# A change to a kernel

A Trainium2 kernel in Tile for eight cores. Each change is traced through the code before it is run; then its result is given, and at the end why.

## The inputs

From the reference program:

~~~python
kernel_name = 'mk_xattn_ffn_d1_seqx_r4_c97a85'
~~~

The reference program's inputs, by name, type and shape, before any split over the cores:

~~~text
x: bfloat16 [8, 512, 256]
ctx_1024: bfloat16 [8, 512, 256]
L0_xattn_w_igate: bfloat16 [4, 768]
L0_xattn_b_igate: bfloat16 [4]
L0_xattn_w_fgate: bfloat16 [4, 768]
L0_xattn_b_fgate: bfloat16 [4]
L0_xattn_ln_weight: bfloat16 [256]
L0_ffn_w_gate: bfloat16 [768, 256]
L0_ffn_w_up: bfloat16 [768, 256]
L0_ffn_w_down: bfloat16 [256, 768]
~~~

## The kernel

This version passes the check below.

~~~python
import math
import ml_dtypes
import numpy as np
import concourse.bass as bass
from concourse import mybir
from concourse.libnrt import CoreAddress
from concourse.replica_groups import get_dma_mask_from_physical, logical_to_physical_core_id
ALL = ("core_a", "core_b", "hbm")
GROUPS = [list(range(8))]
NEG = -1.0e30
def input_shard_spec():
    return {
        "x": (ALL, None, None),
        "ctx_1024": (ALL, None, None),
        "L0_ffn_w_gate": (ALL, None),
        "L0_ffn_w_up": (ALL, None),
        "L0_ffn_w_down": (ALL, None),
    }
def _consts():
    eye = np.eye(128, dtype=np.float32)
    tri = np.triu(np.ones((128, 128), np.float32))
    cf = np.concatenate([eye, tri, np.ones((128, 128), np.float32)], axis=1)
    mask = np.where(tri > 0, 0.0, NEG).astype(np.float32)
    cb = np.concatenate([eye, mask], axis=1).astype(ml_dtypes.bfloat16)
    c4 = np.zeros((4, 4 * 128 + 2 * 128 + 2 * 128 + 4 * 128 + 128 + 4), np.float32)
    o = 0
    for h in range(4):
        c4[h, o + h * 128:o + (h + 1) * 128] = -1.0
    o += 512
    for p in range(2):
        c4[2 * p, o + p * 128:o + p * 128 + 64] = -1.0
        c4[2 * p + 1, o + p * 128 + 64:o + p * 128 + 128] = -1.0
        c4[:, o + 256 + p * 128:o + 256 + (p + 1) * 128] = -c4[:, o + p * 128:o + (p + 1) * 128]
    o += 512
    for h in range(4):
        c4[h, o + h * 128:o + (h + 1) * 128] = 1.0
    o += 512
    c4[:, o:o + 128] = -1.0
    o += 128
    c4[:, o:o + 4] = np.eye(4, dtype=np.float32)
    return cf, cb, c4
def kernel(tc, ins, outs):
    nc = tc.nc
    dt = mybir.dt
    f32, bf, i16, u16 = dt.float32, dt.bfloat16, dt.int16, dt.uint16
    OP, AF, AX = mybir.AluOpType, mybir.ActivationFunctionType, mybir.AxisListType
    V, S, G, T = nc.vector, nc.scalar, nc.gpsimd, nc.tensor
    x, ctx = ins["x"], ins["ctx_1024"]
    out = outs[0]
    cf_np, cb_np, c4_np = _consts()
    cf_d = nc.inline_tensor(cf_np, name="const_f32")
    cb_d = nc.inline_tensor(cb_np, name="const_bf16")
    c4_d = nc.inline_tensor(c4_np, name="const_rows")
    pid = nc.sync.partition_id()
    with tc.sbuf_pool(name="sb", bufs=1) as sb, tc.psum_pool(name="ps", bufs=1) as ps, \
            tc.sbuf_pool(name="wk", bufs=2) as wk:
        def tile(shape, dtype, name, pool=sb, **kw):
            return pool.tile(shape, dtype, name=name, **kw)
        def psA(shape, dtype=f32, name="psa"):
            return ps.tile(shape, dtype, name=name, tag="A", bufs=2)
        def psB(shape, dtype=f32, name="psb"):
            return ps.tile(shape, dtype, name=name, tag="B", bufs=2)
        def psC(shape, dtype=f32, name="psc"):
            return ps.tile(shape, dtype, name=name, tag="C", bufs=1)
        def psY(shape, dtype=f32, name="psy"):
            return ps.tile(shape, dtype, name=name, tag="Y", bufs=1)
        def psH(shape, dtype=f32, name="psh"):
            return ps.tile(shape, dtype, name=name, tag="H", bufs=2)
        S.preload_act_table_set("natural_log_exp_and_others")
        xb = tile([128, 4, 256], bf, "xb")
        cx = tile([128, 4, 256], bf, "cx")
        cfs = tile([128, 384], f32, "cfs")
        cbs = tile([128, 256], bf, "cbs")
        c4s = tile([4, c4_np.shape[1]], f32, "c4s")
        x_v = x[0].rearrange("(c p) d -> p c d", p=128)
        c_v = ctx[0].rearrange("(c p) d -> p c d", p=128)
        nc.sync.dma_start(out=xb[:], in_=x_v)
        nc.scalar.dma_start(out=cx[:], in_=c_v)
        nc.gpsimd.dma_start(out=cbs[:], in_=cb_d[:])
        nc.sync.dma_start(out=cfs[:], in_=cf_d[:])
        nc.scalar.dma_start(out=c4s[:], in_=c4_d[:])
        wif = tile([8, 768], bf, "wif")
        nc.gpsimd.dma_start(out=wif[0:4, :], in_=ins["L0_xattn_w_igate"][:, :])
        nc.gpsimd.dma_start(out=wif[4:8, :], in_=ins["L0_xattn_w_fgate"][:, :])
        brow = tile([1, 8], bf, "brow")
        nc.sync.dma_start(out=brow[:, 0:4], in_=ins["L0_xattn_b_igate"][:].unsqueeze(0))
        nc.sync.dma_start(out=brow[:, 4:8], in_=ins["L0_xattn_b_fgate"][:].unsqueeze(0))
        lnw = tile([128, 256], bf, "lnw")
        nc.scalar.dma_start(out=lnw[:], in_=ins["L0_xattn_ln_weight"][:].unsqueeze(0).to_broadcast([128, 256]))
        wgu = tile([96, 2, 256], bf, "wgu")
        nc.sync.dma_start(out=wgu[:, 0, :], in_=ins["L0_ffn_w_gate"][:, :])
        nc.scalar.dma_start(out=wgu[:, 1, :], in_=ins["L0_ffn_w_up"][:, :])
        wd = tile([32, 768], bf, "wd")
        nc.sync.dma_start(out=wd[:], in_=ins["L0_ffn_w_down"][:, :])
        idf, tri, onef = cfs[:, 0:128], cfs[:, 128:256], cfs[:, 256:384]
        idb, maskb = cbs[:, 0:128], cbs[:, 128:256]
        negsel = c4s[:, 0:512].rearrange("k (h m) -> k h m", h=4)
        negselp = c4s[:, 512:768].rearrange("k (h m) -> k h m", h=2)
        selp = c4s[:, 768:1024].rearrange("k (h m) -> k h m", h=2)
        selc = c4s[:, 1024:1536]
        negone4 = c4s[:, 1536:1664]
        eye4 = c4s[:, 1664:1668]
        oneb = tile([1, 128], bf, "oneb")
        V.memset(oneb[:], 1.0)
        big4 = tile([4, 512], f32, "big4")
        G.memset(big4[:], -3.0e38)
        sbd = tile([128, 3, 2, 130], bf, "sbd")
        G.memset(sbd[:], 0.0)
        kTz = tile([128, 4, 512], bf, "kTz")
        G.memset(kTz[:], 0.0)
        cc = tile([128, 4], f32, "cc")
        V.memset(cc[:, 0:1], 1e-5)
        V.memset(cc[:, 1:2], math.log(8.0))
        V.memset(cc[:, 2:3], math.sqrt(64e-5) * 8e-6)
        st = tile([128, 4, 6], f32, "st")
        mv = tile([128, 4, 2], f32, "mv")
        for c in range(4):
            V.bn_stats(out=st[:, c, :], in_=xb[:, c, :])
        for c in range(4):
            V.bn_aggr(out=mv[:, c, :], in_=st[:, c, :])
        rstd = tile([128, 4], f32, "rstd")
        S.activation(rstd[:], mv[:, :, 1], AF.Ln, bias=cc[:, 0:1])
        S.activation(rstd[:], rstd[:], AF.Exp, scale=-0.5)
        q = tile([128, 4, 256], bf, "q")
        for c in range(4):
            V.tensor_scalar(q[:, c, :], xb[:, c, :], mv[:, c, 0:1], rstd[:, c:c + 1], OP.subtract, OP.mult)
        kps = psA([128, 2, 512], bf, "kps")
        for c in range(4):
            for k in range(2):
                T.transpose(kps[:, k, c * 128:(c + 1) * 128], cx[:, c, k * 128:(k + 1) * 128], idb)
        kT = tile([128, 2, 512], bf, "kT")
        S.copy(kT[:], kps[:])
        for k in range(2):
            for e in range(2):
                r = slice(e * 64, e * 64 + 64)
                G.tensor_copy(kTz[r, 2 * k + e, :], kT[r, k, :])
        wps = psA([128, 6, 8], bf, "wps")
        for k in range(6):
            T.transpose(wps[:, k, :], wif[:, k * 128:(k + 1) * 128], idb[0:8, 0:8])
        wT = tile([128, 6, 8], bf, "wT")
        V.tensor_copy(wT[:], wps[:])
        qps = psB([128, 2, 512], bf, "qps")
        for c in range(4):
            for k in range(2):
                T.transpose(qps[:, k, c * 128:(c + 1) * 128], q[:, c, k * 128:(k + 1) * 128], idb)
        qT = tile([128, 2, 512], bf, "qT")
        V.tensor_copy(qT[:, 0, :], qps[:, 0, :])
        S.copy(qT[:, 1, :], qps[:, 1, :])
        gp = psA([128, 4, 8], f32, "gp")
        for c in range(4):
            T.matmul(gp[:, c, :], lhsT=oneb[:], rhs=brow[:], start=(c == 0), stop=False)
        for c in range(4):
            cs = slice(c * 128, (c + 1) * 128)
            for k in range(4):
                T.matmul(gp[:, c, :], lhsT=kT[:, k % 2, cs], rhs=wT[:, 2 + k, :], start=False, stop=False)
        for c in range(4):
            cs = slice(c * 128, (c + 1) * 128)
            for k in range(2):
                T.matmul(gp[:, c, :], lhsT=qT[:, k, cs], rhs=wT[:, k, :], start=False, stop=(c == 3 and k == 1))
        ea = tile([128, 4, 4], f32, "ea")
        S.activation(ea[:], gp[:, :, 4:8], AF.Abs)
        S.activation(ea[:], ea[:], AF.Exp, scale=-1.0)
        S.activation(ea[:], ea[:], AF.Ln, bias=1.0)
        lf = tile([128, 4, 4], f32, "lf")
        V.tensor_scalar(lf[:], gp[:, :, 4:8], 0.0, None, OP.min)
        ig = tile([128, 4, 4], f32, "ig")
        V.tensor_copy(ig[:], gp[:, :, 0:4])
        V.tensor_tensor(lf[:], lf[:], ea[:], OP.subtract)
        pp = psA([128, 4, 4], f32, "pp")
        T.matmul(pp[:], lhsT=tri, rhs=lf[:].rearrange("p c h -> p (c h)"), start=True, stop=False)
        for c in range(3):
            for c2 in range(c + 1, 4):
                T.matmul(pp[:, c2, :], lhsT=onef, rhs=lf[:, c, :], start=False, stop=(c == 2))
        ac = tile([128, 4, 4], f32, "ac")
        V.tensor_tensor(ac[:], ig[:], pp[:], OP.subtract)
        pc = tile([128, 4, 4], f32, "pc")
        S.copy(pc[:], pp[:])
        ar_p = psA([4, 512], f32, "arp")
        for c in range(4):
            T.transpose(ar_p[:, c * 128:(c + 1) * 128], ac[:, c, :], idf)
        m = tile([4, 512], f32, "m")
        V.tensor_tensor_scan(m[:], ar_p[:], big4[:], -3.0e38, OP.max, OP.max)
        arow = tile([4, 512], f32, "arow")
        S.copy(arow[:], ar_p[:])
        mc_p = psA([128, 4, 4], f32, "mcp")
        for c in range(4):
            T.transpose(mc_p[:, c, :], m[:, c * 128:(c + 1) * 128], idf[0:4, 0:4])
        en = tile([128, 4, 4], f32, "en")
        V.tensor_tensor(en[:], pc[:], mc_p[:], OP.add)
        S.activation(en[:], en[:], AF.Exp, scale=-1.0, bias=cc[:, 1:2])
        rm = tile([4, 3, 4], f32, "rm")
        mr = m[:, 127:511:128]
        V.tensor_tensor(rm[:], mr.unsqueeze(2).to_broadcast([4, 3, 4]),
                        eye4.unsqueeze(1).to_broadcast([4, 3, 4]), OP.mult)
        rb = psA([128, 3, 4], f32, "rb")
        T.matmul(rb[:], lhsT=negone4, rhs=rm[:].rearrange("k i h -> k (i h)"), start=True, stop=True)
        wl = tile([128, 6, 4], f32, "wl")
        pairs = [(i, j) for i in range(1, 4) for j in range(i)]
        for i in range(1, 4):
            o = i * (i - 1) // 2
            V.tensor_tensor(wl[:, o:o + i, :], ac[:, 0:i, :],
                            rb[:, i - 1:i, :].to_broadcast([128, i, 4]), OP.add)
        S.activation(wl[:], wl[:], AF.Exp)
        kw = tile([128, 6, 4, 64], bf, "kw")
        for i in range(1, 4):
            o = i * (i - 1) // 2
            eng = V if i < 3 else G
            for j in range(i):
                eng.tensor_tensor(kw[:, o + j, :, :], cx[:, j, :].rearrange("p (h d) -> p h d", h=4),
                                  wl[:, o + j, :].unsqueeze(2).to_broadcast([128, 4, 64]), OP.mult)
        va = tile([128, 4, 4, 65], bf, "va")
        G.memset(va[:], 1.0)
        vm = tile([128, 16], f32, "vm")
        V.tensor_reduce(vm[:], cx[:].rearrange("p c (h d) -> p (c h) d", h=4), AX.X, OP.add)
        V.tensor_scalar(vm[:], vm[:], 1.0 / 64, None, OP.mult)
        vmv = vm[:].rearrange("p (c h) -> p c h", c=4)
        for c in range(4):
            G.tensor_tensor(va[:, c, :, 0:64], cx[:, c, :].rearrange("p (h d) -> p h d", h=4),
                            vmv[:, c, :].unsqueeze(2).to_broadcast([128, 4, 64]), OP.subtract)
        rt = tile([128, 2, 384], bf, "rt")
        for p in range(2):
            rp = psB([128, 384], f32, "rtp")
            T.matmul(rp[:], lhsT=negselp[:, p, :], rhs=m[:, 128:512], start=True, stop=False)
            T.matmul(rp[:].rearrange("p (i s) -> p i s", i=3), lhsT=selp[:, p, :],
                     rhs=mr.unsqueeze(2).to_broadcast([4, 3, 128]), start=False, stop=True)
            S.activation(rt[:, p, :], rp[:], AF.Exp)
        qs = tile([128, 2, 384], bf, "qs")
        V.tensor_tensor(qs[:], qT[:, :, 128:512], rt[:], OP.mult)
        for i in range(1, 4):
            sp = psA([128, 2, 130], f32, "sp")
            o = i * (i - 1) // 2
            for p in range(2):
                for j in range(i):
                    T.matmul(sp[:, p, :],
                             lhsT=kw[:, o + j, 2 * p:2 * p + 2, :].rearrange("p h d -> p (h d)"),
                             rhs=va[:, j, 2 * p:2 * p + 2, :].rearrange("p h d -> p (h d)"),
                             start=(p == 0 and j == 0), stop=(p == 1 and j == i - 1))
            S.copy(sbd[0:64, i - 1, :, 0:65], sp[0:64, :, 0:65])
            V.tensor_copy(sbd[64:128, i - 1, :, 65:130], sp[64:128, :, 65:130])
        sh = tile([128, 576], bf, "sh")
        def quant_w(w, nb, parts, nm):
            wv = w.rearrange("p (b e) -> p b e", e=32)
            am = tile([parts, nb], f32, "am" + nm)
            V.tensor_reduce(am[:], wv, AX.X, OP.max, apply_absolute_value=True)
            sc = tile([parts, nb], f32, "sc" + nm)
            V.tensor_scalar(sc[:], am[:], 1.0 / 7.0, 1e-12, OP.mult, OP.max)
            iv = tile([parts, nb], f32, "iv" + nm)
            V.reciprocal(iv[:], sc[:])
            qi = tile([parts, nb, 32], i16, "qi" + nm)
            V.tensor_tensor(qi[:], wv, iv[:].unsqueeze(2).to_broadcast([parts, nb, 32]), OP.mult)
            qb = tile([parts, nb, 32], bf, "qb" + nm)
            V.tensor_scalar(qb[:], qi[:], -8.0, 7.0, OP.max, OP.min)
            dq = tile([parts, nb, 32], bf, "dq" + nm)
            G.tensor_tensor(dq[:], qb[:], sc[:].unsqueeze(2).to_broadcast([parts, nb, 32]), OP.mult)
            return dq[:].rearrange("p b e -> p (b e)")
        dgu = quant_w(wgu[:].rearrange("p a b -> p (a b)"), 16, 96, "g")
        ddn = quant_w(wd[:], 24, 32, "d")
        gps = psA([128, 4, 96], bf, "gps")
        for a in range(4):
            T.transpose(gps[:, a, :], dgu[:, a * 128:(a + 1) * 128], idb[0:96, 0:96])
        S.copy(sh[:, 0:384], gps[:].rearrange("p a b -> p (a b)"))
        dps = psA([128, 6, 32], bf, "dps")
        ddv = ddn.rearrange("o (r c i) -> o c r i", r=8, c=6)
        ddt = tile([32, 6, 128], bf, "ddt")
        V.tensor_copy(ddt[:].rearrange("o c (r i) -> o c r i", r=8), ddv)
        for a in range(6):
            T.transpose(dps[:, a, :], ddt[:, a, :], idb[0:32, 0:32])
        S.copy(sh[:, 384:576], dps[:].rearrange("p a b -> p (a b)"))
        wall = tile([128, 8, 576], bf, "wall")
        with tc.collective(replica_groups=GROUPS, shared_outs=[wall[:]], sems=1) as col:
            inc = col.remote_dma_broadcast_einops(wall[:], sh[:], remote_sem=col.sems[0], repeat="R p c -> S p R c")
            col.wait_inc(col.sems[0], inc, acquire=[wall[:]])
        wgt = tile([128, 4, 6, 8, 16], bf, "wgt")
        wv_ = wall[:, :, 0:384].rearrange("p r (a c i) -> p a c r i", a=4, c=6)
        for a in range(4):
            for ic in range(6):
                G.tensor_copy(wgt[:, a, ic, :, :], wv_[:, a, ic, :, :])
        w1 = tile([128, 256], f32, "w1")
        V.tensor_scalar(w1[:], lnw[:], 1.0, None, OP.add)
        x1 = tile([128, 4, 256], f32, "x1")
        hT = [psH([128, 512], f32, f"hT{k}") for k in range(2)]
        hm = tile([128, 4], f32, "hm")
        for c in range(4):
            cs = slice(c * 128, (c + 1) * 128)
            lg = psB([128, 4, 128], f32, "lg")
            T.matmul(lg[:], lhsT=idb, rhs=maskb.unsqueeze(1).to_broadcast([128, 4, 128]), start=True, stop=False)
            for h in range(4):
                T.matmul(lg[:, h, :], lhsT=negsel[:, h, :], rhs=m[:, cs], start=False, stop=False)
            T.matmul(lg[:].rearrange("p h s -> p (h s)"), lhsT=arow[:, cs], rhs=selc, start=False, stop=True)
            qk = psC([128, 4, 128], f32, "qk")
            for h in range(4):
                T.matmul(qk[:, h, :], lhsT=kTz[:, h, cs], rhs=qT[:, h // 2, cs], start=(h == 0), stop=(h == 3))
            ex = tile([128, 4, 128], bf, "ex", wk)
            S.activation(ex[:], lg[:], AF.Exp)
            ct = tile([128, 4, 128], bf, "ct", wk)
            V.tensor_tensor(ct[:], ex[:], qk[:], OP.mult)
            y = psY([128, 4, 65], f32, "y")
            for h in range(4):
                T.matmul(y[:, h, :], lhsT=ct[:, h, :], rhs=va[:, c, h, :], start=(h == 0), stop=(c == 0 and h == 3))
            if c:
                for p in range(2):
                    T.matmul(y[:, 2 * p:2 * p + 2, :].rearrange("p h d -> p (h d)"),
                             lhsT=qs[:, p, (c - 1) * 128:c * 128], rhs=sbd[:, c - 1, p, :],
                             start=False, stop=(p == 1))
            ysq = tile([128, 4, 64], f32, "ysq", wk)
            S.activation(ysq[:], y[:, :, 0:64], AF.Square)
            nn = tile([128, 4], f32, "nn", wk)
            S.activation(nn[:], y[:, :, 64], AF.Abs)
            V.tensor_tensor(nn[:], nn[:], en[:, c, :], OP.max)
            S.activation(nn[:], nn[:], AF.Square, scale=math.sqrt(64e-5), bias=cc[:, 2:3])
            vs = tile([128, 4], f32, "vs", wk)
            V.tensor_reduce(vs[:], ysq[:], AX.X, OP.add)
            V.tensor_tensor(vs[:], vs[:], nn[:], OP.add)
            S.activation(vs[:], vs[:], AF.Ln, scale=1.0 / 64)
            S.activation(vs[:], vs[:], AF.Exp, scale=-0.5)
            yn = tile([128, 4, 64], f32, "yn", wk)
            V.tensor_tensor(yn[:], y[:, :, 0:64], vs[:].unsqueeze(2).to_broadcast([128, 4, 64]), OP.mult)
            ynf = yn[:].rearrange("p h d -> p (h d)")
            G.tensor_tensor(ynf, ynf, w1[:], OP.mult)
            G.tensor_tensor(x1[:, c, :], ynf, xb[:, c, :], OP.add)
            s2 = tile([128, 6], f32, "s2", wk)
            m2 = tile([128, 2], f32, "m2", wk)
            V.bn_stats(out=s2[:], in_=x1[:, c, :])
            V.bn_aggr(out=m2[:], in_=s2[:])
            r2 = tile([128, 1], f32, "r2", wk)
            S.activation(r2[:], m2[:, 1:2], AF.Ln, bias=cc[:, 0:1])
            S.activation(r2[:], r2[:], AF.Exp, scale=-0.5)
            hx = tile([128, 256], f32, "hx", wk)
            V.tensor_scalar(hx[:], x1[:, c, :], m2[:, 0:1], r2[:], OP.subtract, OP.mult)
            V.tensor_reduce(hm[:, c:c + 1], hx[:], AX.X, OP.max, apply_absolute_value=True)
            for k in range(2):
                T.transpose(hT[k][:, cs], hx[:, k * 128:(k + 1) * 128], idf)
        def gmax(parts, nm):
            loc = tile([128, 1], f32, "loc" + nm)
            V.tensor_reduce(loc[:], parts, AX.X, OP.max)
            tp = psA([1, 128], f32, "tp" + nm)
            T.transpose(tp[:], loc[:], idf)
            l1 = tile([1, 1], f32, "l1" + nm)
            V.tensor_reduce(l1[:], tp[:], AX.X, OP.max)
            ev = tile([1, 8], f32, "ev" + nm)
            with tc.collective(replica_groups=GROUPS, shared_outs=[ev[:]], sems=1) as col:
                inc = col.remote_dma_broadcast_einops(ev[:], l1[:], remote_sem=col.sems[0], repeat="R p c -> S p (R c)")
                col.wait_inc(col.sems[0], inc, acquire=[ev[:]])
            bp = psA([128, 8], f32, "bp" + nm)
            T.matmul(bp[:], lhsT=onef[0:1, :], rhs=ev[:], start=True, stop=True)
            g = tile([128, 1], f32, "g" + nm)
            V.tensor_reduce(g[:], bp[:], AX.X, OP.max)
            return g
        def scales(g, nm, fold=1.0, div=None):
            s_ = tile([128, 1], f32, "s" + nm)
            V.tensor_scalar(s_[:], g[:], 1.0 / 32767.0, 1e-12, OP.mult, OP.max)
            i_ = tile([128, 1], f32, "i" + nm)
            V.reciprocal(i_[:], s_[:])
            return s_, i_
        gx = gmax(hm[:], "x")
        sx, ix = scales(gx, "x")
        xi = tile([128, 2, 512], i16, "xi")
        xq = tile([128, 2, 512], bf, "xq")
        S.activation(xi[:, 0, :], hT[0][:], AF.Copy, scale=ix[:])
        V.tensor_scalar(xi[:, 1, :], hT[1][:], ix[:], None, OP.mult)
        for k in range(2):
            V.tensor_scalar(xq[:, k, :], xi[:, k, :], sx[:], None, OP.mult)
        gf = tile([128, 6, 512], f32, "gf")
        uf = tile([128, 6, 512], f32, "uf")
        gm = tile([128, 6], f32, "gm")
        um = tile([128, 6], f32, "um")
        ring = [psB, psB, psC, psY, psH, psH]
        n = 0
        for mat, dst, mx in ((0, gf, gm), (1, uf, um)):
            for ic in range(6):
                pt = ring[n % 6]([128, 512], f32, f"gu{mat}{ic}")
                n += 1
                for k in range(2):
                    T.matmul(pt[:], lhsT=wgt[:, mat * 2 + k, ic, :, :].rearrange("p r i -> p (r i)"), rhs=xq[:, k, :], start=(k == 0), stop=(k == 1))
                S.copy(dst[:, ic, :], pt[:])
                V.tensor_reduce(mx[:, ic:ic + 1], pt[:], AX.X, OP.max, apply_absolute_value=True)
        gg = gmax(gm[:], "g")
        sg, igv = scales(gg, "g")
        gu = gmax(um[:], "u")
        su, iuv = scales(gu, "u")
        hsg = tile([128, 1], f32, "hsg")
        V.tensor_scalar(hsg[:], sg[:], 0.5, None, OP.mult)
        gq = tile([128, 6, 512], i16, "gq")
        th = tile([128, 6, 512], f32, "th")
        sq = tile([128, 6, 512], u16, "sq")
        pf = tile([128, 6, 512], f32, "pf")
        uq = tile([128, 6, 512], i16, "uq")
        pm = tile([128, 6], f32, "pm")
        for ic in range(6):
            G.tensor_scalar(gq[:, ic, :], gf[:, ic, :], igv[:], 1.0, OP.mult, OP.mult)
            S.activation(th[:, ic, :], gq[:, ic, :], AF.Tanh, scale=hsg[:])
            V.tensor_scalar(sq[:, ic, :], th[:, ic, :], 32768.0, 32768.0, OP.mult, OP.add)
            V.tensor_tensor(pf[:, ic, :], gq[:, ic, :], sq[:, ic, :], OP.mult)
            V.tensor_reduce(pm[:, ic:ic + 1], pf[:, ic, :], AX.X, OP.max, apply_absolute_value=True)
            S.activation(uq[:, ic, :], uf[:, ic, :], AF.Copy, scale=iuv[:])
        gp_ = gmax(pm[:], "p")
        f1 = tile([128, 1], f32, "f1")
        V.tensor_scalar(f1[:], sg[:], 1.0 / 65536.0, None, OP.mult)
        gpr = tile([128, 1], f32, "gpr")
        V.tensor_tensor(gpr[:], gp_[:], f1[:], OP.mult)
        sp_, ip_ = scales(gpr, "p")
        cp = tile([128, 1], f32, "cp")
        V.tensor_tensor(cp[:], ip_[:], f1[:], OP.mult)
        pq = tile([128, 6, 512], i16, "pq")
        of = tile([128, 6, 512], f32, "of")
        om = tile([128, 6], f32, "om")
        for ic in range(6):
            S.activation(pq[:, ic, :], pf[:, ic, :], AF.Copy, scale=cp[:])
            V.tensor_tensor(of[:, ic, :], pq[:, ic, :], uq[:, ic, :], OP.mult)
            V.tensor_reduce(om[:, ic:ic + 1], of[:, ic, :], AX.X, OP.max, apply_absolute_value=True)
        go = gmax(om[:], "o")
        f2 = tile([128, 1], f32, "f2")
        V.tensor_tensor(f2[:], sp_[:], su[:], OP.mult)
        gor = tile([128, 1], f32, "gor")
        V.tensor_tensor(gor[:], go[:], f2[:], OP.mult)
        so, io = scales(gor, "o")
        co = tile([128, 1], f32, "co")
        V.tensor_tensor(co[:], io[:], f2[:], OP.mult)
        oi = tile([128, 6, 512], i16, "oi")
        oq = tile([128, 6, 512], bf, "oq")
        for ic in range(6):
            V.tensor_scalar(oi[:, ic, :], of[:, ic, :], co[:], None, OP.mult)
            S.activation(oq[:, ic, :], oi[:, ic, :], AF.Copy)
        ob = [tile([128, 256], bf, f"ob{c}") for c in range(4)]
        every = [tile([128, 8, 256], bf, f"every{c}") for c in range(4)]
        ring2 = [psB, psB, psC, psY]
        for c in range(4):
            pt = ring2[c]([128, 256], f32, f"dn{c}")
            for ic in range(6):
                T.matmul(pt[:], lhsT=oq[:, ic, c * 128:(c + 1) * 128],
                         rhs=wall[:, :, 384 + ic * 32:384 + (ic + 1) * 32],
                         start=(ic == 0), stop=(ic == 5))
            V.scalar_tensor_tensor(ob[c][:], pt[:], so[:], x1[:, c, :], OP.mult, OP.add)
        with tc.collective(replica_groups=GROUPS, shared_outs=[e[:] for e in every], sems=4) as col:
            for arm in tc.SwitchCoreId([mybir.EngineType.Pool], n=128):
                rank = arm.logical % 8
                base = arm.logical - rank
                root = logical_to_physical_core_id(base, 0)
                if rank:
                    peer = CoreAddress.from_physical(root)
                    mask = get_dma_mask_from_physical(logical_to_physical_core_id(arm.logical, 0), root)
                    for c in range(4):
                        col.remote_dma(every[c][:, rank], ob[c][:], remote_sem=col.sems[c], pid=peer.pnc,
                                       routing_id=peer.rid, dma_engine_mask=mask)
                else:
                    tot = sum(bin(get_dma_mask_from_physical(logical_to_physical_core_id(base + r, 0), root)).count("1")
                              for r in range(1, 8))
                    col.wait_entry_barrier(synchronizes=[e[:] for e in every])
                    for c in range(4):
                        col.wait_inc(col.sems[c], tot, acquire=[every[c][:]])
        out_v = out.rearrange("r (c p) d -> c p r d", p=128)
        with tc.If(pid == 0):
            for c in range(4):
                nc.sync.dma_start(out=out_v[c, :, 0, :], in_=ob[c][:])
                nc.sync.dma_start(out=out_v[c, :, 1:8, :], in_=every[c][:, 1:8, :])
~~~

## The check

Each version is built for the chip and then run in the instruction-level simulator with its race detector on. The run must end, and the outputs must be finite and agree with the reference within bounds. A version can fail by a data race, a semaphore race, a deadlock, NaN or inf, wrong values, a read of memory that it has not written, or a refusal by the build. The simulator fills memory that was never written with NaN and refuses most reads of bytes that still belong to an earlier tile. Tile gives a tile its slot at its first write; tiles of one tag take their slots in the order in which the code first writes them, while other ready work may be reordered; a deadlock over slots is found when the kernel is built. The race detector takes semaphore waits and drains, with what follows from them, as order. Queue order serves between TensorE's matmuls and transposes, except in the row-tile case below; on another engine it does not order a compute instruction's write after an earlier compute instruction's read, whatever the distance. It also counts as data races, when nothing orders them, two engines on one PSUM bank and 32-partition quadrant, reads included; two matmuls from different row tiles of one tiling mode into one bank and quadrant; and two Pool instructions in which different Q7 cores both read or both write the same 16 partitions, the cores being counted from each operand's start partition. A wait on an engine's compute instruction covers its earlier compute instructions. Most reads of SBUF or PSUM bytes last written under another tensor's name are refused, padding included.

## Change 1, to the kernel above

~~~diff
--- before.py
+++ after.py
@@ -8,12 +8,11 @@
 ALL = ("core_a", "core_b", "hbm")
 GROUPS = [list(range(8))]
 NEG = -1.0e30
+SLOT = [1, 2, 3, 5, 6, 7]
 def input_shard_spec():
     return {
         "x": (ALL, None, None),
         "ctx_1024": (ALL, None, None),
-        "L0_ffn_w_gate": (ALL, None),
-        "L0_ffn_w_up": (ALL, None),
         "L0_ffn_w_down": (ALL, None),
     }
 def _consts():
@@ -87,9 +86,10 @@
         nc.sync.dma_start(out=brow[:, 4:8], in_=ins["L0_xattn_b_fgate"][:].unsqueeze(0))
         lnw = tile([128, 256], bf, "lnw")
         nc.scalar.dma_start(out=lnw[:], in_=ins["L0_xattn_ln_weight"][:].unsqueeze(0).to_broadcast([128, 256]))
-        wgu = tile([96, 2, 256], bf, "wgu")
-        nc.sync.dma_start(out=wgu[:, 0, :], in_=ins["L0_ffn_w_gate"][:, :])
-        nc.scalar.dma_start(out=wgu[:, 1, :], in_=ins["L0_ffn_w_up"][:, :])
+        wgu = tile([128, 2, 256], bf, "wgu")
+        row = (pid * 6 // 8) * 128
+        nc.sync.dma_start(out=wgu[:, 0, :], in_=ins["L0_ffn_w_gate"][bass.ds(row, 128), :])
+        nc.sync.dma_start(out=wgu[:, 1, :], in_=ins["L0_ffn_w_up"][bass.ds(row, 128), :])
         wd = tile([32, 768], bf, "wd")
         nc.sync.dma_start(out=wd[:], in_=ins["L0_ffn_w_down"][:, :])
         idf, tri, onef = cfs[:, 0:128], cfs[:, 128:256], cfs[:, 256:384]
@@ -237,7 +237,7 @@
                              start=(p == 0 and j == 0), stop=(p == 1 and j == i - 1))
             S.copy(sbd[0:64, i - 1, :, 0:65], sp[0:64, :, 0:65])
             V.tensor_copy(sbd[64:128, i - 1, :, 65:130], sp[64:128, :, 65:130])
-        sh = tile([128, 576], bf, "sh")
+        sh = tile([128, 704], bf, "sh")
         def quant_w(w, nb, parts, nm):
             wv = w.rearrange("p (b e) -> p b e", e=32)
             am = tile([parts, nb], f32, "am" + nm)
@@ -253,28 +253,20 @@
             dq = tile([parts, nb, 32], bf, "dq" + nm)
             G.tensor_tensor(dq[:], qb[:], sc[:].unsqueeze(2).to_broadcast([parts, nb, 32]), OP.mult)
             return dq[:].rearrange("p b e -> p (b e)")
-        dgu = quant_w(wgu[:].rearrange("p a b -> p (a b)"), 16, 96, "g")
+        dgu = quant_w(wgu[:].rearrange("p a b -> p (a b)"), 16, 128, "g")
         ddn = quant_w(wd[:], 24, 32, "d")
-        gps = psA([128, 4, 96], bf, "gps")
+        gps = psA([128, 4, 128], bf, "gps")
         for a in range(4):
-            T.transpose(gps[:, a, :], dgu[:, a * 128:(a + 1) * 128], idb[0:96, 0:96])
-        S.copy(sh[:, 0:384], gps[:].rearrange("p a b -> p (a b)"))
+            T.transpose(gps[:, a, :], dgu[:, a * 128:(a + 1) * 128], idb)
+        S.copy(sh[:, 0:512], gps[:].rearrange("p a b -> p (a b)"))
         dps = psA([128, 6, 32], bf, "dps")
-        ddv = ddn.rearrange("o (r c i) -> o c r i", r=8, c=6)
-        ddt = tile([32, 6, 128], bf, "ddt")
-        V.tensor_copy(ddt[:].rearrange("o c (r i) -> o c r i", r=8), ddv)
         for a in range(6):
-            T.transpose(dps[:, a, :], ddt[:, a, :], idb[0:32, 0:32])
-        S.copy(sh[:, 384:576], dps[:].rearrange("p a b -> p (a b)"))
-        wall = tile([128, 8, 576], bf, "wall")
+            T.transpose(dps[:, a, :], ddn[:, a * 128:(a + 1) * 128], idb[0:32, 0:32])
+        S.copy(sh[:, 512:704], dps[:].rearrange("p a b -> p (a b)"))
+        wall = tile([128, 8, 704], bf, "wall")
         with tc.collective(replica_groups=GROUPS, shared_outs=[wall[:]], sems=1) as col:
             inc = col.remote_dma_broadcast_einops(wall[:], sh[:], remote_sem=col.sems[0], repeat="R p c -> S p R c")
             col.wait_inc(col.sems[0], inc, acquire=[wall[:]])
-        wgt = tile([128, 4, 6, 8, 16], bf, "wgt")
-        wv_ = wall[:, :, 0:384].rearrange("p r (a c i) -> p a c r i", a=4, c=6)
-        for a in range(4):
-            for ic in range(6):
-                G.tensor_copy(wgt[:, a, ic, :, :], wv_[:, a, ic, :, :])
         w1 = tile([128, 256], f32, "w1")
         V.tensor_scalar(w1[:], lnw[:], 1.0, None, OP.add)
         x1 = tile([128, 4, 256], f32, "x1")
@@ -330,30 +322,29 @@
             V.tensor_reduce(hm[:, c:c + 1], hx[:], AX.X, OP.max, apply_absolute_value=True)
             for k in range(2):
                 T.transpose(hT[k][:, cs], hx[:, k * 128:(k + 1) * 128], idf)
-        def gmax(parts, nm):
+        def gm_local(parts, nm):
             loc = tile([128, 1], f32, "loc" + nm)
             V.tensor_reduce(loc[:], parts, AX.X, OP.max)
-            tp = psA([1, 128], f32, "tp" + nm)
-            T.transpose(tp[:], loc[:], idf)
-            l1 = tile([1, 1], f32, "l1" + nm)
+            tp = psA([128, 128], f32, "tp" + nm)
+            T.matmul(tp[:], lhsT=loc[:].to_broadcast([128, 128]), rhs=idf, start=True, stop=True)
+            return tp
+        def gm_send(tp, nm):
+            l1 = tile([128, 1], f32, "l1" + nm)
             V.tensor_reduce(l1[:], tp[:], AX.X, OP.max)
-            ev = tile([1, 8], f32, "ev" + nm)
+            ev = tile([128, 8], f32, "ev" + nm)
             with tc.collective(replica_groups=GROUPS, shared_outs=[ev[:]], sems=1) as col:
                 inc = col.remote_dma_broadcast_einops(ev[:], l1[:], remote_sem=col.sems[0], repeat="R p c -> S p (R c)")
                 col.wait_inc(col.sems[0], inc, acquire=[ev[:]])
-            bp = psA([128, 8], f32, "bp" + nm)
-            T.matmul(bp[:], lhsT=onef[0:1, :], rhs=ev[:], start=True, stop=True)
-            g = tile([128, 1], f32, "g" + nm)
-            V.tensor_reduce(g[:], bp[:], AX.X, OP.max)
-            return g
-        def scales(g, nm, fold=1.0, div=None):
+            return ev
+        def gm_scale(ev, nm, floor):
+            jk = tile([128, 8], f32, "jk" + nm)
             s_ = tile([128, 1], f32, "s" + nm)
-            V.tensor_scalar(s_[:], g[:], 1.0 / 32767.0, 1e-12, OP.mult, OP.max)
+            V.tensor_scalar(jk[:], ev[:], 1.0 / 32767.0, floor, OP.mult, OP.max)
+            V.tensor_reduce(s_[:], jk[:], AX.X, OP.max)
             i_ = tile([128, 1], f32, "i" + nm)
             V.reciprocal(i_[:], s_[:])
             return s_, i_
-        gx = gmax(hm[:], "x")
-        sx, ix = scales(gx, "x")
+        sx, ix = gm_scale(gm_send(gm_local(hm[:], "x"), "x"), "x", 1e-12)
         xi = tile([128, 2, 512], i16, "xi")
         xq = tile([128, 2, 512], bf, "xq")
         S.activation(xi[:, 0, :], hT[0][:], AF.Copy, scale=ix[:])
@@ -365,19 +356,22 @@
         gm = tile([128, 6], f32, "gm")
         um = tile([128, 6], f32, "um")
         ring = [psB, psB, psC, psY, psH, psH]
-        n = 0
-        for mat, dst, mx in ((0, gf, gm), (1, uf, um)):
-            for ic in range(6):
-                pt = ring[n % 6]([128, 512], f32, f"gu{mat}{ic}")
-                n += 1
-                for k in range(2):
-                    T.matmul(pt[:], lhsT=wgt[:, mat * 2 + k, ic, :, :].rearrange("p r i -> p (r i)"), rhs=xq[:, k, :], start=(k == 0), stop=(k == 1))
-                S.copy(dst[:, ic, :], pt[:])
-                V.tensor_reduce(mx[:, ic:ic + 1], pt[:], AX.X, OP.max, apply_absolute_value=True)
-        gg = gmax(gm[:], "g")
-        sg, igv = scales(gg, "g")
-        gu = gmax(um[:], "u")
-        su, iuv = scales(gu, "u")
+        def proj(mat, ic, dst, mx):
+            pt = ring[ic]([128, 512], f32, f"gu{mat}{ic}")
+            for k in range(2):
+                T.matmul(pt[:], lhsT=wall[:, SLOT[ic], (mat * 2 + k) * 128:(mat * 2 + k + 1) * 128], rhs=xq[:, k, :],
+                         start=(k == 0), stop=(k == 1))
+            S.copy(dst[:, ic, :], pt[:])
+            V.tensor_reduce(mx[:, ic:ic + 1], pt[:], AX.X, OP.max, apply_absolute_value=True)
+        for ic in range(6):
+            proj(0, ic, gf, gm)
+        tpg = gm_local(gm[:], "g")
+        proj(1, 0, uf, um)
+        evg = gm_send(tpg, "g")
+        proj(1, 1, uf, um)
+        proj(1, 2, uf, um)
+        proj(1, 3, uf, um)
+        sg, igv = gm_scale(evg, "g", 1e-12)
         hsg = tile([128, 1], f32, "hsg")
         V.tensor_scalar(hsg[:], sg[:], 0.5, None, OP.mult)
         gq = tile([128, 6, 512], i16, "gq")
@@ -385,51 +379,105 @@
         sq = tile([128, 6, 512], u16, "sq")
         pf = tile([128, 6, 512], f32, "pf")
         uq = tile([128, 6, 512], i16, "uq")
+        uqa = tile([128, 6, 512], i16, "uqa")
         pm = tile([128, 6], f32, "pm")
+        proj(1, 4, uf, um)
+        proj(1, 5, uf, um)
+        tpu = gm_local(um[:], "u")
+        def f_gq(ic):
+            if ic == 0:
+                S.activation(gq[:, ic, :], gf[:, ic, :], AF.Copy, scale=igv[:])
+            else:
+                G.tensor_scalar(gq[:, ic, :], gf[:, ic, :], igv[:], 1.0, OP.mult, OP.mult)
+        def f_sq(ic):
+            (G if 0 < ic < 5 else V).tensor_scalar(sq[:, ic, :], th[:, ic, :], 32768.0, 32768.0, OP.mult, OP.add)
+        def f_pf(ic):
+            V.tensor_tensor(pf[:, ic, :], gq[:, ic, :], sq[:, ic, :], OP.mult)
+        def f_pm(ic):
+            V.tensor_reduce(pm[:, ic:ic + 1], pf[:, ic, :], AX.X, OP.max, apply_absolute_value=True)
+        def f_uqa(ic):
+            S.activation(uqa[:, ic, :], uf[:, ic, :], AF.Abs, scale=iuv[:])
+        f_gq(0)
+        f_gq(1)
+        f_gq(2)
+        S.activation(th[:, 0, :], gq[:, 0, :], AF.Tanh, scale=hsg[:])
+        S.activation(th[:, 1, :], gq[:, 1, :], AF.Tanh, scale=hsg[:])
+        f_sq(0)
+        evu = gm_send(tpu, "u")
+        f_pf(0)
+        f_sq(1)
+        f_gq(3)
+        S.activation(th[:, 2, :], gq[:, 2, :], AF.Tanh, scale=hsg[:])
+        f_pm(0)
+        f_pf(1)
+        f_sq(2)
+        f_gq(4)
+        S.activation(th[:, 3, :], gq[:, 3, :], AF.Tanh, scale=hsg[:])
+        su, iuv = gm_scale(evu, "u", 1e-12)
+        f_pm(1)
+        f_pf(2)
+        f_sq(3)
+        f_gq(5)
+        f_uqa(0)
+        S.activation(th[:, 4, :], gq[:, 4, :], AF.Tanh, scale=hsg[:])
+        f_pm(2)
+        f_pf(3)
+        f_sq(4)
+        f_uqa(1)
+        S.activation(th[:, 5, :], gq[:, 5, :], AF.Tanh, scale=hsg[:])
+        f_pm(3)
+        f_sq(5)
+        f_pf(4)
+        f_pm(4)
+        f_pf(5)
+        f_pm(5)
+        for ic in range(2, 6):
+            f_uqa(ic)
+        tpp = gm_local(pm[:], "p")
+        f1 = tile([128, 1], f32, "f1")
+        G.tensor_scalar(f1[:], sg[:], 1.0 / 65536.0, 0.0, OP.mult, OP.add)
+        e1 = tile([128, 1], f32, "e1")
+        V.tensor_scalar(e1[:], f1[:], 1e12, None, OP.mult)
+        V.reciprocal(e1[:], e1[:])
+        evp = gm_send(tpp, "p")
         for ic in range(6):
-            G.tensor_scalar(gq[:, ic, :], gf[:, ic, :], igv[:], 1.0, OP.mult, OP.mult)
-            S.activation(th[:, ic, :], gq[:, ic, :], AF.Tanh, scale=hsg[:])
-            V.tensor_scalar(sq[:, ic, :], th[:, ic, :], 32768.0, 32768.0, OP.mult, OP.add)
-            V.tensor_tensor(pf[:, ic, :], gq[:, ic, :], sq[:, ic, :], OP.mult)
-            V.tensor_reduce(pm[:, ic:ic + 1], pf[:, ic, :], AX.X, OP.max, apply_absolute_value=True)
-            S.activation(uq[:, ic, :], uf[:, ic, :], AF.Copy, scale=iuv[:])
-        gp_ = gmax(pm[:], "p")
-        f1 = tile([128, 1], f32, "f1")
-        V.tensor_scalar(f1[:], sg[:], 1.0 / 65536.0, None, OP.mult)
-        gpr = tile([128, 1], f32, "gpr")
-        V.tensor_tensor(gpr[:], gp_[:], f1[:], OP.mult)
-        sp_, ip_ = scales(gpr, "p")
-        cp = tile([128, 1], f32, "cp")
-        V.tensor_tensor(cp[:], ip_[:], f1[:], OP.mult)
+            V.tensor_scalar(uq[:, ic, :], uf[:, ic, :], iuv[:], None, OP.mult)
+        sp_, cp = gm_scale(evp, "p", e1[:])
         pq = tile([128, 6, 512], i16, "pq")
-        of = tile([128, 6, 512], f32, "of")
+        pqa = tile([128, 6, 512], i16, "pqa")
+        jo = tile([128, 512], bf, "jo")
         om = tile([128, 6], f32, "om")
         for ic in range(6):
-            S.activation(pq[:, ic, :], pf[:, ic, :], AF.Copy, scale=cp[:])
-            V.tensor_tensor(of[:, ic, :], pq[:, ic, :], uq[:, ic, :], OP.mult)
-            V.tensor_reduce(om[:, ic:ic + 1], of[:, ic, :], AX.X, OP.max, apply_absolute_value=True)
-        go = gmax(om[:], "o")
+            S.activation(pqa[:, ic, :], pf[:, ic, :], AF.Abs, scale=cp[:])
+            G.tensor_scalar(pq[:, ic, :], pf[:, ic, :], cp[:], 1.0, OP.mult, OP.mult)
+            V.tensor_tensor_reduce(jo[:], pqa[:, ic, :], uqa[:, ic, :], 1.0, 0.0, OP.mult, OP.max, om[:, ic:ic + 1])
+        tpo = gm_local(om[:], "o")
         f2 = tile([128, 1], f32, "f2")
-        V.tensor_tensor(f2[:], sp_[:], su[:], OP.mult)
-        gor = tile([128, 1], f32, "gor")
-        V.tensor_tensor(gor[:], go[:], f2[:], OP.mult)
-        so, io = scales(gor, "o")
-        co = tile([128, 1], f32, "co")
-        V.tensor_tensor(co[:], io[:], f2[:], OP.mult)
+        V.scalar_tensor_tensor(f2[:], sp_[:], f1[:], su[:], OP.mult, OP.mult)
+        e2 = tile([128, 1], f32, "e2")
+        V.tensor_scalar(e2[:], f2[:], 1e12, None, OP.mult)
+        V.reciprocal(e2[:], e2[:])
+        s_o, co = gm_scale(gm_send(tpo, "o"), "o", e2[:])
+        so = tile([128, 1], f32, "so")
+        V.tensor_tensor(so[:], s_o[:], f2[:], OP.mult)
         oi = tile([128, 6, 512], i16, "oi")
         oq = tile([128, 6, 512], bf, "oq")
-        for ic in range(6):
-            V.tensor_scalar(oi[:, ic, :], of[:, ic, :], co[:], None, OP.mult)
-            S.activation(oq[:, ic, :], oi[:, ic, :], AF.Copy)
         ob = [tile([128, 256], bf, f"ob{c}") for c in range(4)]
         every = [tile([128, 8, 256], bf, f"every{c}") for c in range(4)]
         ring2 = [psB, psB, psC, psY]
-        for c in range(4):
+        def quant_o(c):
+            cs = slice(c * 128, (c + 1) * 128)
+            V.scalar_tensor_tensor(oi[:, :, cs], pq[:, :, cs], co[:], uq[:, :, cs], OP.mult, OP.mult)
+            S.copy(oq[:, :, cs], oi[:, :, cs])
+        quant_o(0)
+        for c in range(4):
+            cs = slice(c * 128, (c + 1) * 128)
             pt = ring2[c]([128, 256], f32, f"dn{c}")
             for ic in range(6):
-                T.matmul(pt[:], lhsT=oq[:, ic, c * 128:(c + 1) * 128],
-                         rhs=wall[:, :, 384 + ic * 32:384 + (ic + 1) * 32],
+                T.matmul(pt[:], lhsT=oq[:, ic, cs], rhs=wall[:, :, 512 + ic * 32:512 + (ic + 1) * 32],
                          start=(ic == 0), stop=(ic == 5))
+            if c < 3:
+                quant_o(c + 1)
             V.scalar_tensor_tensor(ob[c][:], pt[:], so[:], x1[:, c, :], OP.mult, OP.add)
         with tc.collective(replica_groups=GROUPS, shared_outs=[e[:] for e in every], sems=4) as col:
             for arm in tc.SwitchCoreId([mybir.EngineType.Pool], n=128):
@@ -452,4 +500,5 @@
         with tc.If(pid == 0):
             for c in range(4):
                 nc.sync.dma_start(out=out_v[c, :, 0, :], in_=ob[c][:])
+            for c in range(4):
                 nc.sync.dma_start(out=out_v[c, :, 1:8, :], in_=every[c][:, 1:8, :])
~~~

### Trace

1. Hunks in order.
 - `SLOT` is added; gate and up leave `input_shard_spec`, so each core holds them whole.
 - `wgu` becomes [128,2,256], loaded at `bass.ds(row, 128)` from a `pid` expression on the sync queue.
 - `sh` grows to 704 columns, `gps` to [128,4,128]; `ddt` goes; `wall` is [128,8,704]; `wgt` goes.
 - `gmax`/`scales` become `gm_local`, `gm_send`, `gm_scale`: PSUM tag A, [128,8] `ev`, new `jk`, names "s"+nm and "i"+nm.
 - The projection loop becomes `proj` over `ring[ic]`, reading `wall` through `SLOT`.
 - The gate stage is pipelined by hand; some `sq` work moves to Pool; `uqa` is new.
 - The p and o stages change: `pqa`, `jo`, `tensor_tensor_reduce`, `e1`, `e2`, `s_o`, a new tile "so".
 - Down projection: `quant_o` by column block; `wall` offset 512.
 - Output DMAs are split into two loops.

2. Row choice: `row = (pid * 6 // 8) * 128`. For pid 0..7 the quotient is 0,0,1,2,3,3,4,5, so rows run from 0 to 640, and 640+128 = 768 is the whole height (eight old shards of 96). `SLOT = [1, 2, 3, 5, 6, 7]` picks ranks holding blocks 0,1,2,3,4,5. Each block is present once; ranks 0 and 4 are duplicates left unread. The mapping is right.

3. Do gate and down still agree on feature order? The old chunk `ic` held features r*96+ic*16+i, and `ddv` permuted down to match. The new chunk holds ic*128..ic*128+127, and `ddn[:, a * 128:(a + 1) * 128]` takes the same columns. Gate lands in `sh[:, 0:512]`, down in `sh[:, 512:704]`: 704 columns, all written. The read `512 + ic*32` ends at 704 for ic=5. Blocks of 32 quantize along a row and do not depend on the row split. Consistent.

4. `gm_local`: lhsT is `loc` [128,1] broadcast to 128 columns, rhs is the identity `idf`. Output [m,n] = loc[n] on every m, so each partition sees all 128 maxima, and `l1` is [128,1] with the same value everywhere. Output is 512 bytes in one bank, first matmul with `start=True`. `ev` is [128,8], and the broadcast writes column R from rank R; `wait_inc` acquires it before `jk` reads it. All eight columns have writers.

5. Slots of tag A (two): `tpx`, `tpg`, `tpu`, `tpp`, `tpo` are first written in that order, and each is freed by its `l1` reduction. `tpg` is live across proj(1,0) only, and proj uses tags B, C, Y, H. At most two A tiles are live. For H, `gu04` waits for `hT0`, whose last reader is the `xi` activation, earlier in the dataflow. No cycle there.

6. Arithmetic of p: `e1` = 1/(f1*1e12) = 1e-12/f1, so `s_` = max(gp/32767, 1e-12/f1) = old sp/f1 and its reciprocal is the old `cp`. `f2` = sp_*f1*su gives the old product. For o: `s_o` = so/f2, `co` = f2/so, and `so = s_o*f2`. The algebra holds up to rounding. With sg at least 1e-12, f1*1e12 stays near 1e-5 or more, so no inf.

7. Operands: `G.tensor_scalar(sq...)` reads and writes SBUF only, so the rule that GpSimd cannot touch PSUM is kept. `pq` on Pool reads `pf` in SBUF; `uqa` and `pqa` are int16 magnitudes of at most 32767, and |p|*|u| has the maximum of |p*u|. `jo` is a discarded bf16 output while `om` is fp32. Pool operands all start at partition 0, so the cores own the same partitions. th = 1.0 gives 65536 against u16 on Pool; that needs a gate near 12 or more, and the Trainium skill does not say how Pool converts it. This stays a small risk.

8. Closures: `f_uqa` uses `iuv`, assigned by `gm_scale(evu, "u", 1e-12)` before `f_uqa(0)`. `quant_o` uses `co`, `pq`, `uq`, all written earlier; quant_o(0) covers columns 0..127 and the last trip 384..511, each before the matmul that reads it.

9. New names against existing tags. The helper passes `name=name` with no tag for `sb` tiles, and the pool has `bufs=1`; the tag is then the name, since otherwise all tiles through the one helper would share one slot. Question: does a new name coincide with a live tile? `gm_scale(..., "g", ...)` makes "ig", also the name of the early gate tile `ig` [128,4,4]. That tile's last reader is the `ac` subtraction, long before, so the slot is free in turn; the old `scales(gg, "g")` had the same succession.

10. The o stage: `s_o, co = gm_scale(gm_send(tpo, "o"), "o", e2[:])` executes `s_ = tile([128, 1], f32, "s" + nm)`, whose name is "so". Next comes `so = tile([128, 1], f32, "so")`: the same pool, the same name, one slot. Then `V.tensor_tensor(so[:], s_o[:], f2[:], OP.mult)` is the first write of the second "so" and also a read of the first.

11. Tracing the slot: the first "so" takes it at the `tensor_reduce` into `s_`. Its readers are `V.reciprocal(i_[:], s_[:])` and the multiply of step 10. Its release waits on all accessors, the multiply included. The multiply, as first writer of the second "so", needs that one slot released. The instruction waits for a release that waits for the instruction itself. No reordering helps. In the old code "so" was made once, by `scales(gor, "o")`, so the collision is new. "sp" in `sb` has its other holder in the PSUM pool, a different pool, and closes.

12. Remaining: the split output loops read the same `ob` and `every` tiles inside the same `If`; nothing is left unwritten. Space: removing `wgt`, `ddt` and `of` outweighs `uqa`, `pqa` and `jo`.

13. Weighing: the `sq` conversion is only possible and needs extreme inputs. The single slot of "so" is certain on every schedule and is met while the kernel is built, before any data moves. The forecast is a slot deadlock at the build.

Verdict before the run: it deadlocks (chance of passing: 4 in 100).

### Result

The version deadlocked.

~~~text
concourse.bass_interp.DeadlockException: Deadlock detected!
Tile so_806 (needed by I-807, InstTensorTensor from kernel.py::462) is waiting for a slot of tag 'so' (without tag= or offset=, a tile's tag is its name) of pool 'sb' (bufs=1); all of that tag's slots are held by so_801.
If the tiles on a line above must be live at the same time, raise bufs= for their tag or give some of them another tag.
Core 0, ins I-829, InstTensorScalarPtr from kernel.py::481 deadlocked waiting for instruction I-807, InstTensorTensor from kernel.py::462 to complete in instruction I-829
Core 0, ins I-839, InstTensorScalarPtr from kernel.py::481 deadlocked waiting for instruction I-807, InstTensorTensor from kernel.py::462 to complete in instruction I-839
Core 0, ins I-860, BassTileSwitchBlock from kernel.py::483 deadlocked waiting for instruction I-849, InstTensorScalarPtr from kernel.py::481 to complete in instruction I-860
Core 0, ins I-860, BassTileSwitchBlock from kernel.py::483 deadlocked waiting for instruction I-829, InstTensorScalarPtr from kernel.py::481 to complete in instruction I-860
Core 0, ins I-1389, BassTileConditionalBlock from kernel.py::500 deadlocked waiting for instruction I-1325, InstRemoteWaitInc from kernel.py::498 to complete in instruction I-1389
Core 0, ins I-1389, BassTileConditionalB
~~~

## Trying a fix

Steps 10 and 11 found this: `so_801` is the scale made inside `gm_scale`, and `so_806` is the tile first written by I-807, the line 462 multiply that still reads `so_801`. Tag 'so' has one slot. A repair can give the product a tag of its own.

~~~diff
--- before.py
+++ after.py
@@ -459,5 +459,5 @@
         V.reciprocal(e2[:], e2[:])
         s_o, co = gm_scale(gm_send(tpo, "o"), "o", e2[:])
-        so = tile([128, 1], f32, "so")
+        so = tile([128, 1], f32, "sout")
         V.tensor_tensor(so[:], s_o[:], f2[:], OP.mult)
         oi = tile([128, 6, 512], i16, "oi")
~~~

The name `sout` occurs nowhere else in the pool, so the multiply waits only for its inputs and the line 481 readers follow. It adds one 4-byte column, padded, to SBUF. No other generated name meets a live tile: `ig` is dead by then and `sp` lies in another pool. What remains is a fault hidden behind the build, such as the Pool conversion of `sq` or rounding near a step of the quantizer. Both seem less likely than a pass. Chance of passing: 86 in 100.

The patched version passed the check.

The run confirms that giving the product the tag `sout` cures the fault for the check: the kernel builds and its outputs pass (the patched version was not run on a chip). The patch adds no order and gives up no overlap and no part of the change. The code shows no other place that must be mended; "ig" is also used twice, but its first holder is dead by then.

## Why change 1 failed

The deciding rule is one slot per tag in a bufs=1 pool whose tiles pass no bufs= of their own, released only after the last accessor of the tile that holds it. The first half stands in the message, the second in how Tile releases tiles. Before the change `scales(gor, "o")` made "so" once and its value was used directly, so nothing else asked for that name.

On a chip this fault cannot appear, since the build never finishes a program.

On a chip. The build stops while the instructions are being ordered, so no program exists and nothing reaches a chip.

The trace in hindsight. The forecast of a slot deadlock was right, and steps 10 and 11 decided it. One sentence of step 7 is too wide: "Pool operands all start at partition 0" holds for the changed lines, but the unchanged `G.tensor_copy(kTz[r, 2 * k + e, :], kT[r, k, :])` starts at partition 64 when `e` is 1. The forecast does not rest on it.

Step 9 inferred that a tile's tag is its name, and the message states it. Its "ig" succession closes, since the patched version keeps both holders and builds.

Step 7 left open how Pool converts 65536 into u16. The patched version has the same lines and agrees with the reference on the drawn inputs; whether they reach such gates is not shown. The row map, slot order and scale algebra of steps 2 to 6 also stand in the patched version.

To carry over. When a helper builds tile names from a prefix and a suffix in a bufs=1 pool, expand every name and compare it with the other tiles of that pool. In such a pool, with no tag, offset or bufs of its own, a second tile of the same name can never get the slot if its first write reads the earlier tile, or if the earlier tile has another access that must come after that write. Where all accesses of the earlier tile can come first, the name may be used again.
